# A change to a kernel

A Trainium2 kernel in raw Bass. Each change is traced through the code before it is run; then its result is given, and at the end why.

## The inputs

The reference program's inputs, by name, type and shape:

~~~text
x: float32 [128, 32, 128]
itok_B_0_8: int32 [128]
itok_B_0_2: int32 [128]
L0_cond_W1: float32 [10, 128, 32]
L0_cond_b1: float32 [10, 32]
L0_cond_W2: float32 [10, 32, 128]
L0_cond_b2: float32 [10, 128]
L0_cond_gamma: float32 [10, 128]
L0_cond_beta: float32 [10, 128]
L0_ffn_w_gate: float32 [512, 128]
L0_ffn_w_up: float32 [512, 128]
L0_ffn_w_down: float32 [128, 512]
L1_cond_wi: float32 [5, 128, 512]
L1_cond_wo: float32 [5, 512, 128]
L1_cond_swi: float32 [2, 128, 512]
L1_cond_swo: float32 [2, 512, 128]
L1_cond_g1: float32 [384, 128]
L1_cond_g2: float32 [128, 3]
L1_ffn_ln1_g: float32 [128]
L1_ffn_ln1_b: float32 [128]
L1_ffn_w_qkv: float32 [128, 384]
L1_ffn_b_qkv: float32 [384]
L1_ffn_w_o: float32 [128, 128]
L1_ffn_b_o: float32 [128]
L1_ffn_ln2_g: float32 [128]
L1_ffn_ln2_b: float32 [128]
L1_ffn_gate_w: float32 [128, 8]
L1_ffn_gate_b: float32 [8]
L1_ffn_W1: float32 [8, 128, 512]
L1_ffn_b1: float32 [8, 512]
L1_ffn_W2: float32 [8, 512, 128]
L1_ffn_b2: float32 [8, 128]
~~~

## The kernel

This version passes the check below. Parts that the changes do not touch are left out, as marked.

~~~python
from collections import namedtuple
from contextlib import ExitStack
import numpy as np
import concourse.bass as bass
from concourse import mybir
F32 = mybir.dt.float32
F32R = mybir.dt.float32r
BF16 = mybir.dt.bfloat16
I32 = mybir.dt.int32
ALU = mybir.AluOpType
ACT = mybir.ActivationFunctionType
AX = mybir.AxisListType.X
P = 128
B, S, D = 128, 32, 128
T = B * S
LANG, AD = 10, 32
LA = LANG * AD
INNER = 512
TYPES, NSH = 5, 2
H, DK = 16, 8
E = 8
FF = 512
KF = FF // P
# ... lines 24 to 26 left out
BT = P // S
TT = (B + TYPES * (BT - 1)) // BT
# ... lines 29 to 34 left out
AT = (2 * AB * SB * P - E * (P - 1)) // P
AT -= AT % XR
EB = ET - AT
ROWS = E * T + E * P
RW = D + 2
# ... lines 40 to 45 left out
B_SWI = 2 * TYPES * KF
# ... lines 47 to 50 left out
MAGIC = 1.5 * 2.0 ** 23
OFF = -1.0e30
EPS = 1e-5
HG = H // 4
GW = D // HG
NT = T // P
LO = 32
# ... lines 58 to 60 left out
def adaln_ffn_moe_kernel(nc, a, out):
    ctx = ExitStack()
    def sb(name, shape, dt=F32, stack=None):
        return (stack or ctx).enter_context(nc.sbuf_tensor(name, shape, dt))
    def pb(name, shape, dt=F32, stack=None):
        return (stack or ctx).enter_context(nc.psum_tensor(name, shape, dt))
    def sem(name, stack=None):
        if name in kept:
            return kept[name]
        handle = sems[-1].enter_context(nc.semaphore(name))
        numbers.append(handle.num)
        return handle
# ... lines 73 to 77 left out
    with ctx:
# ... lines 79 to 81 left out
        ident = sb("ident", [P, P])
        tri = sb("tri", [P, P])
        ones = sb("ones", [P, P])
        hmask = sb("hmask", [P, HG])
        low_part = sb("low_part", [P, 1])
        type_slot = sb("type_slot", [P, S], I32)
        type_of_tile = sb("type_of_tile", [1, TT], I32)
# ... lines 89 to 91 left out
        x1_dram = nc.dram_tensor("x1_dram", (T, D), F32, kind="Internal").ap()
        xs_dram = nc.dram_tensor("xs_dram", (TT * P, D), F32, kind="Internal").ap()
        eo_dram = nc.dram_tensor("eo_dram", (TT * P, D), F32, kind="Internal").ap()
        v_dram = nc.dram_tensor("v_dram", (T, D), F32, kind="Internal").ap()
        rows_dram = nc.dram_tensor("rows_dram", (ROWS, RW), F32, kind="Internal").ap()
# ... lines 97 to 129 left out
        b1, b2, ln2 = sb("b1", [E * KF, P]), sb("b2", [P, E * D]), sb("ln2", [P, 2])
        bT = sb("p_bT", [P, E * KF])
        cws = sb("cws", [P, NSH * KF, 2, D], F32R)
        cwo = sb("cwo", [P, NSH * KF, D])
        with ExitStack() as cond:
            cwt = sb("cwt", [P, B_SWI, D], stack=cond)
# ... lines 136 to 138 left out
            trashi = sb("p_trashi", [P, XR, TAG], I32, cond)
            prep = Prepared(*(rowT, spread, tile_of, none, half, vs, x10, wraw, wgm, lng, lnb, bcol, bqk, bkm, bvr, bv, quad, wo,
                      bo, g1, g2, gT, gw, gwm, gbias, gb2, c, wide, base, trash, part, idt, trib, oneb, run, trashi, bT))
            with ExitStack() as layer0:
                x1 = sb("x1", [P, S, D], stack=layer0)
                w1 = sb("w1a", [P, LA], stack=layer0)
                w2 = sb("w2a", [P, 3, D], stack=layer0)
                bias1 = sb("bias1", [P, LA], F32R, layer0)
                tab = sb("tab", [P, 3, D], F32R, layer0)
                lang1h = sb("lang1h", [P, B], F32R, layer0)
                gb = sb("gb", [P, 2, D], stack=layer0)
                wgq = sb("wgq", [P, INNER], BF16, layer0)
                wuq = sb("wuq", [P, INNER], BF16, layer0)
                wdq = sb("wdq", [P, KF, D], BF16, layer0)
# ... lines 153 to 164 stand in the diff
        biases = (b1, b2, ln2, sb("w2", [P, E * FF]), sb("w1", [P, E * FF]))
        layer_one(nc, a, sb, pb, sem, ident, ones, hmask, type_slot, x1t, eo_dram, v_dram, rows_dram, y_dram,
                  cws, cwo, prep, expert_of_tile, row_of_tile, row_low, row_high, biases)
        combine(nc, sb, sem, x1t, y_dram, out)
def carry(eng, signal):
    eng.wait_ge(signal, 1)
def after(eng, signal, value):
    if not (isinstance(value, int) and value <= 0):
        eng.wait_ge(signal, value)
def rolled(eng, step, tiles, unroll, drain, tail=1, head=1):
    for t in range(head * unroll):
        step(t // unroll, t, t % unroll)
    rounds = tiles // unroll
    with eng.Fori(head, rounds - tail) as n:
        for c in range(unroll):
            step(n, unroll * n + c, c)
    for t in range(tiles - tail * unroll, tiles + drain):
        step(t // unroll, t, t % unroll)
def behind(n, t, c, lag, unroll):
    return n + (c - lag) // unroll, t - lag, (c - lag) % unroll
# ... lines 185 to 191 stand in the diff
        bhi = sb("s_bhi", [2 * LO, LA], F32R, st)
# ... lines 193 to 229 stand in the diff
            def _(sp):
                sp.dma_start(consts[:], a["consts"]).then_inc(ld_c, 16)
                sp.dma_start(x1[:, 0:SB, :], a["x"][:, 0:SB, :]).then_inc(x_loaded[0], 16)
                sp.dma_start(w1[:], a["W1"]).then_inc(w_loaded, 16)
# ... lines 234 to 246 stand in the diff
                    act.dma_start(braw[r:r + LANG, :], a["b1"].to_broadcast([LANG, LA])).then_inc(ld_t, 16)
                    act.dma_start(traw[r:r + LANG, :, :], a["tab"]).then_inc(ld_t, 16)
                for q in range(1, NB):
                    act.dma_start(x1[:, q * SB:(q + 1) * SB, :], a["x"][:, q * SB:(q + 1) * SB, :])\
                       .then_inc(x_loaded[q], 16)
            @block.gpsimd
            def _(pool):
                pool.memset(zero[:], 0.0).then_inc(cleared, 1)
                pool.memset(braw[:], 0.0)
                pool.memset(traw[:], 0.0).then_inc(cleared, 1)
                pool.wait_ge(ld_t, 16 * 5)
                for n, r in enumerate((0, LO)):
                    v = braw[r:r + LO, :].rearrange("p (l c) -> p l c", l=LANG)
                    pool.affine_select(out=v, in_=v, compare_op=ALU.is_equal, fill=OFF if n == 0 else 0.0, base=0,
                                       pattern=[[-1, LANG], [0, AD]], channel_multiplier=1).then_inc(diag, 1)
                    pool.wait_ge(diag, n + 1)
            @block.vector
            def _(dve):
                done = [0]
                def link(ins):
                    done[0] += 1
                    ins.then_inc(step, 1)
                    dve.wait_ge(step, done[0])
                nc.vector.memset(w2[KT[-1][1]:P, len(KT) - 1, :], 0.0)
                dve.wait_ge(ld_c, 16)
                nc.vector.tensor_copy(ident[:], consts[:, C_I:C_T])
                nc.vector.tensor_copy(tri[:], consts[:, C_T:C_1])
# ... lines 274 to 302 stand in the diff
                nc.vector.tensor_copy(thi[:], traw[0:2 * LO])
                nc.vector.tensor_copy(tab[2 * LO:P], traw[2 * LO:P])
                nc.vector.tensor_copy(bias1[2 * LO:P, :], braw[2 * LO:P, :])
                nc.vector.tensor_copy(lang1h[2 * LO:P, :], braw[2 * LO:P, 0:B])
                dve.wait_ge(diag, 2)
                link(nc.vector.tensor_copy(bhi[:], braw[0:2 * LO, :]))
                nc.vector.tensor_copy(tab[0:LO], thi[0:LO].bitcast(F32))
                nc.vector.tensor_copy(bias1[0:LO, :], bhi[0:LO, :].bitcast(F32))
# ... lines 311 to 345 stand in the diff
        y = sb("l_y", [P, 2, SB, D], stack=st)
        bs = sb("l_bs", [P, SB, 6], stack=st)
        mv = sb("l_mv", [P, SB, 2], stack=st)
        ve = sb("l_ve", [P, SB], stack=st)
        rs = sb("l_rs", [P, SB], stack=st)
        half = sb("l_half", [P, SB], stack=st)
        nm = sb("l_nm", [P, SB, D], stack=st)
        ng = sb("l_ng", [P, SB, D], stack=st)
# ... lines 354 to 361 left out
        g = sb("l_g", [P, 2, INNER], stack=st)
        m = sb("l_m", [P, 2, 2, INNER], stack=st)
        mq = sb("l_mq", [P, 2, INNER], stack=st)
# ... lines 365 to 375 left out
        pu = pb("l_pu", [P, INNER], stack=st)
        pm = pb("l_pm", [P, INNER], stack=st)
        po = pb("l_po", [P, 2, D], stack=st)
        raw_loaded = sem("l_raw_loaded", st)
        sent = sem("b_sent", st)
        x1_stored, wo_loaded = sem("l_x1_stored", st), sem("l_wo_loaded", st)
# ... lines 382 to 384 left out
        s_ = {n: sem("l_" + n, st) for n in names}
        (x_turned, xT_made, z_made, hid_made, a_made, aT_made, a_turned, y_made, stats, mv_made, ve_made, rs_made,
         nm_made, ng_made, nrm_made, amx_made, sc_made, qs_made, xq_made, xq_turned, xqT_made, g_prod, u_prod, g_made, m_made,
         am_made, sc2_made, qs2_made, mq_made, m_turned, mqT_made, o_made, x1_made, parted, halfed,
         magic_made, hid_padded) = (s_[n] for n in names)
        def block_ok(b):
            return 0 <= b < NB
        def pair_ok(p):
            return 0 <= p < NP2
        with nc.Block(no_gpsimd_drain=True) as block:
            @block.tensor
# ... lines 396 to 401 stand in the diff
                        pe.wait_ge(*turns_free[0])
                    after(pe, z_made, NK * (b - 1))
                    for u in range(SB):
                        last = nc.tensor.transpose(turns[:, u, :], x1[:, b * SB + u, :], ident[:])
                    last.then_inc(x_turned, 1)
                    turns_free[0] = (xT_made, b + 1)
                def first(b, k):
                    o, m_ = KT[k]
# ... lines 410 to 412 left out
                    nc.tensor.matmul(z[0:m_, :], w1[:, o:o + m_], xT[:, b % 2], start=True, stop=False)
                    nc.tensor.matmul(z[0:m_, :], bias1[:, o:o + m_], lang1h[:, None, :].to_broadcast([P, SB, B]),
                                     start=False, stop=True).then_inc(z_made, 1)
                def second(b):
# ... lines 417 to 419 left out
                    nc.tensor.matmul(pa[:], tab[:, 2, :], lang1h[:, None, :].to_broadcast([P, SB, B]),
# ... lines 421 to 426 left out
                def turn_back(b):
# ... lines 428 to 430 left out
                    for u in range(SB):
                        last = nc.tensor.transpose(turns[:, u, :], aT[:, u * B:(u + 1) * B], ident[:])
                    last.then_inc(a_turned, 1)
                    turns_free[0] = (y_made, b + 1)
                def turn_rows(b):
                    pe.wait_ge(xq_made, b + 1)
                    if turns_free[0]:
                        pe.wait_ge(*turns_free[0])
                    for u in range(SB):
                        last = nc.tensor.transpose(turns[:, u, :], xq[:, u, :], ident[:])
                    last.then_inc(xq_turned, 1)
                    turns_free[0] = (xqT_made, b + 1)
# ... lines 443 to 448 stand in the diff
                    after(pe, m_made, s)
                    nc.tensor.matmul(pu[:], xqT[:, b % 2, c], wuq[:], start=True, stop=True).then_inc(u_prod, 1)
                def turn_inner(p):
                    for n, dst in enumerate((pm, pa)):
                        pe.wait_ge(mq_made, 2 * p + n + 1)
                        if n == 0:
                            after(pe, mqT_made, 2 * p - 1)
                        elif pa_free[0]:
                            pe.wait_ge(*pa_free[0])
                        for k in range(KF):
                            last = nc.tensor.transpose(dst[:, k * P:(k + 1) * P], mq[:, n, k * P:(k + 1) * P], ident[:])
                        last.then_inc(m_turned, 1)
                    pa_free[0] = (mqT_made, 2 * p + 2)
                def down(p):
                    pe.wait_ge(mqT_made, 2 * p + 2)
                    after(pe, x1_made, p)
                    for n in range(2):
                        for k in range(KF):
                            last = nc.tensor.matmul(po[:, n, :], mqT[:, n, k * P:(k + 1) * P], wdq[:, k, :],
                                                    start=(k == 0), stop=(k == KF - 1))
                    last.then_inc(o_made, 1)
# ... lines 470 to 475 stand in the diff
                        second(i + 2)
                    if block_ok(i):
                        up(2 * i, 1)
                    if block_ok(i + 2):
                        turn_back(i + 2)
                    if block_ok(i + 3):
                        first(i + 3, 0)
# ... lines 483 to 502 left out
            def _(act):
# ... lines 504 to 512 left out
                def sums(b):
# ... lines 514 to 533 left out
                def inner_turned(p):
                    for n, src in enumerate((pm, pa)):
# ... lines 536 to 538 left out
                        act.activation(mqT[:, n, :], src[:], ACT.Copy, bias=-MAGIC).then_inc(mqT_made, 1)
                act.dma_start(rows_dram.rearrange("(p a r) d -> p a (r d)", p=P, r=ZW // RW),
                              zero[:, None, :].to_broadcast([P, ROWS * RW // (P * ZW), ZW])).then_inc(slots_cleared, 16)
# ... lines 542 to 571 left out
            def _(dve):
                def residual(b):
                    dve.wait_ge(a_turned, b + 1)
                    after(dve, nm_made, b - 1)
                    nc.vector.tensor_tensor(y[:, b % 2], turns[:], x1[:, b * SB:(b + 1) * SB, :], ALU.add).then_inc(y_made, 1)
# ... lines 577 to 588 left out
                def rows(b):
                    dve.wait_ge(nrm_made, b + 1)
                    nc.vector.tensor_reduce(amx[:], nrm[:, b % 2], AX, ALU.max, apply_absolute_value=True).then_inc(amx_made, 1)
# ... lines 592 to 594 left out
                    nc.vector.reciprocal(qs[:], sc[:]).then_inc(qs_made, 1)
# ... lines 596 to 604 left out
                def inner(p, n):
# ... lines 606 to 609 left out
                    nc.vector.scalar_tensor_tensor(m[:, p % 2, n, :], pu[:], su[:, (s // SB) % 2, s % SB:s % SB + 1],
                                                   g[:, n, :], ALU.mult, ALU.mult).then_inc(m_made, 1)
                def scales(p):
                    dve.wait_ge(m_made, 2 * p + 2)
                    nc.vector.tensor_reduce(am2[:], m[:, p % 2], AX, ALU.max, apply_absolute_value=True).then_inc(am_made, 1)
                    dve.wait_ge(am_made, p + 1)
                    nc.vector.tensor_scalar(sc2[:], am2[:], 1e-5, 1.0 / 127.0, ALU.max, ALU.mult).then_inc(sc2_made, 1)
                    dve.wait_ge(sc2_made, p + 1)
                    nc.vector.reciprocal(qs2[:, p % 2, :], sc2[:]).then_inc(qs2_made, 1)
                    nc.vector.tensor_scalar(sd[:, p % 2, :], sc2[:], wsc[:, 2:3], 127.0, ALU.mult, ALU.mult)
                def outer(p):
                    dve.wait_ge(o_made, p + 1)
                    for n in range(2):
                        v = x1[:, 2 * p + n, :]
                        last = nc.vector.scalar_tensor_tensor(v, po[:, n, :], sd[:, p % 2, n:n + 1], v, ALU.mult, ALU.add)
# ... lines 625 to 630 stand in the diff
                    if block_ok(i + 1):
                        rows(i + 1)
                    if block_ok(i + 2):
                        residual(i + 2)
                    if block_ok(i):
                        inner(2 * i, 1)
                    if block_ok(i + 2):
                        statistics(i + 2)
# ... lines 639 to 648 left out
            def _(sp):
                def store(b):
                    sp.wait_ge(x1_made, 2 * b + 2)
                    sp.dma_start(x1_dram.rearrange("(b s) d -> b s d", b=B)[:, b * SB:(b + 1) * SB, :],
                                 x1[:, b * SB:(b + 1) * SB, :]).then_inc(x1_stored, 16)
                sp.dma_start(raw[:], a["cw"][:, B_SWI:B_SWO, :]).then_inc(raw_loaded, 16)
                sp.dma_start(cwo[:], a["cw"][:, B_SWO:CB, :]).then_inc(wo_loaded, 16)
                sp.dma_start(cwt[:], a["cw"][:, 0:B_SWI, :]).then_inc(wo_loaded, 16)
# ... lines 657 to 672 left out
            def _(pool):
# ... lines 674 to 691 left out
                def part(n):
                    c = slice(n * KF, (n + 1) * KF)
                    pool.wait_ge(raw_loaded, 16)
                    pool.tensor_copy(cws[:, c, 0], raw[:, c]).then_inc(parted, 1)
                    pool.wait_ge(parted, 2 * n + 1)
                    pool.tensor_tensor(cws[:, c, 1], raw[:, c], cws[:, c, 0].bitcast(F32), ALU.subtract).then_inc(parted, 1)
                def scatter(p):
# ... lines 699 to 701 left out
                    for s in (2 * p, 2 * p + 1):
                        pool.indirect_dma_start(xs_dram, bass.IndirectOffsetOnAxis(ap=type_slot[:, s:s + 1], axis=0),
                                                x1[:, s, :], None).then_inc(sent, 16)
                pool.memset(half[:], -0.5).then_inc(halfed, 1)
                pool.wait_ge(halfed, 1)
                pool.wait_ge(rows_cleared, 16)
# ... lines 708 to 717 left out
                pool.wait_ge(sent, 16 * S)
def typed_experts(nc, sb, pb, sem, ident, ones, tri, hmask, low_part, type_slot, type_of_tile, x1_dram, x1t, xs_dram, eo_dram,
# ... lines 720 to 723 left out
    with ExitStack() as st:
# ... lines 725 to 733 left out
        offs = sb("e_offs", [P, P], stack=st)
# ... lines 735 to 745 left out
        py = [pb(f"e_py{q}", [P, 512], stack=st) for q in range(2)]
        loaded = [sem(f"e_loaded{q}", st) for q in range(U)]
        w_held = sem("e_w_held", st)
        stored = [sem(f"e_stored{q}", st) for q in range(R)]
        x_turned, xT_made, a_summed, c_summed, a_made, c_made, y_summed, y_made = (
            sem("e_" + n, st) for n in ("x_turned", "xT_made", "a_summed", "c_summed", "a_made", "c_made", "y_summed", "y_made"))
        names = ("part_made spread_made gslot_made g_turned g_high g_low rows_summed lnb_made offs_made wg_made b_summed bnat_made "
                 "b_turned b_made trash_made wide_made g_z gh_made g_summed halfed ones_made xt_loaded").split()
        s_ = {n: sem("e_" + n, st) for n in names}
        (part_made, spread_made, gslot_made, g_turned, g_high, g_low, rows_summed, lnb_made, offs_made, wg_made, b_summed, bnat_made,
         b_turned, b_made, trash_made, wide_made, g_z, gh_made, g_summed, halfed, ones_made, xt_loaded) = (s_[n] for n in names)
        with nc.Block(no_gpsimd_drain=True) as block:
            @block.sync
            def _(sp):
                for q in range(U):
                    sp.dma_start(xs[:, q], xs_dram[q * P:(q + 1) * P, :]).then_inc(loaded[q], 16)
                def step(n, t, c):
                    if within(t + U, TT):
                        sp.wait_ge(x_turned, t + 1)
                        sp.dma_start(xs[:, c], xs_dram[bass.ds((t + U) * P, P), :]).then_inc(loaded[c], 16)
# ... lines 766 to 773 left out
                for q in range(R):
                    sp.wait_ge(stored[q], 16 * (TT // R))
# ... lines 776 to 785 left out
            def _(pe):
                held = {}
                def gate_first():
                    pe.wait_ge(a_made, TT)
                    pe.wait_ge(c_made, TT)
# ... lines 791 to 804 left out
                def sums_of_biases():
                    pe.wait_ge(xT_made, TT)
# ... lines 807 to 809 left out
                    pe.wait_ge(y_made, TT)
# ... lines 811 to 816 left out
                    nc.tensor.matmul(py[0][:, 2 * D:2 * D + E], offs[:], gw[:], start=True, stop=True).then_inc(b_summed, 1)
# ... lines 818 to 824 left out
                def turn(n, t, c):
# ... lines 826 to 828 left out
                    nc.tensor.transpose(pT[q][:, 0:P], xs[:, c], ident[:]).then_inc(x_turned, 1)
# ... lines 830 to 851 left out
                nc.tensor.transpose(py[0][:, 0:B], x10[:], ident[:]).then_inc(g_turned, 1)
# ... lines 853 to 855 left out
                def step(n, t, c):
# ... lines 857 to 871 left out
            def _(act):
# ... lines 873 to 877 left out
                def hold(n, t, c):
# ... lines 879 to 881 left out
                    act.activation(to, w1[:, bass.ds(e * KF, KF), :], ACT.Copy).then_inc(w_held, 1)
# ... lines 883 to 892 left out
                def step(n, t, c):
# ... lines 894 to 906 left out
            def _(dve):
# ... lines 908 to 917 left out
                def step(n, t, c):
# ... lines 919 to 922 left out
                def constants_made():
# ... lines 924 to 926 left out
                    nc.vector.tensor_copy(slotf[:], type_slot[:, 0:1]).then_inc(part_made, 1)
                    nc.vector.tensor_copy(lnb2[:], lnb[:].to_broadcast([P, 2]))
                    nc.vector.tensor_copy(lnbc[:], lnb[:].to_broadcast([P, P])).then_inc(lnb_made, 1)
                    dve.wait_ge(part_made, 2)
                    nc.vector.tensor_copy(spread[:].rearrange("p (k s) -> p k s", k=BT),
                                          quarter[:, :, None].to_broadcast([P, BT, S])).then_inc(spread_made, 1)
                    nc.vector.tensor_scalar(gslot[:], tile_of[:], slotf[:, 0:1], None, ALU.mult).then_inc(gslot_made, 1)
                    nc.vector.tensor_copy(offs[:], gbc[:, 1:2].to_broadcast([P, P])).then_inc(offs_made, 1)
# ... lines 935 to 945 left out
                    nc.vector.tensor_scalar(wide[:], c[:, C_W:C_O], -1.0, float(E), ALU.mult, ALU.add).then_inc(wide_made, 1)
                    dve.wait_ge(trash_made, 1)
                    nc.vector.tensor_scalar(part[:], trash[:, 0:1], -float(2 * T), None, ALU.add).then_inc(trash_made, 1)
# ... lines 949 to 952 left out
                    for k in range(2):
                        nc.vector.tensor_scalar(place[:, k:k + 1], part[:], float(NT), float(k * T), ALU.mult, ALU.add).then_inc(trash_made, 1)
# ... lines 955 to 958 left out
                nc.vector.tensor_tensor(xl[:], py[0][:, 0:B], xh[:].bitcast(F32), ALU.subtract).then_inc(g_low, 1)
# ... lines 960 to 973 left out
def layer_one(nc, a, sb, pb, sem, ident, ones, hmask, type_slot, x1t, eo_dram, v_dram, rows_dram, y_dram,
# ... lines 975 to 981 left out
    with ExitStack() as st:
        b1, b2, gbc, ew2, ew1 = biases
# ... lines 984 to 1025 left out
        both = sb("u_both", [P, SB, E], BF16, st)
# ... lines 1027 to 1029 left out
        slotw = sb("u_slotw", [P, 2, SB], stack=st)
        dl, ex, ex1 = (sb("u_" + n, [P, SB], stack=st) for n in ("dl", "ex", "ex1"))
        count, lens, endt, rend = (sb("u_" + n, [P, E], stack=st) for n in ("count", "lens", "endt", "rend"))
# ... lines 1033 to 1035 left out
        cnti = sb("u_cnti", [P, E], I32, st)
        cnts = sb("u_cnts", [P, E], I32, st)
        past, gaps, rises = (sb("u_" + n, [P, E - 1, EB], stack=st) for n in ("past", "gaps", "rises"))
        totile, gsum, rowf, rsum, over, room = (sb("u_" + n, [P, EB], stack=st) for n in
                                                ("totile", "gsum", "rowf", "rsum", "over", "room"))
# ... lines 1041 to 1056 left out
        py = pb("u_py", [P, W], stack=st)
# ... lines 1058 to 1065 left out
        s_ = {n: sem("u_" + n, st) for n in names}
# ... lines 1067 to 1074 left out
        o_ = {n: sem("u_" + n, st) for n in once}
        (e0_loaded, g_summed, gT_made, g_first, gr_made, g_second, gate_step, ge_made, gwts_made, wtok_summed, wtok_made,
         end_step, late_loaded, exp_ready) = (o_[n] for n in once)
        eo_loaded = [sem(f"u_eo_loaded{q}", st) for q in range(2)]
        sent = [sem(f"u_sent{q}", st) for q in range(RB)]
        v_loaded = [sem(f"v_loaded{q}", st) for q in range(VU)]
        v_sent = [sem(f"v_sent{q}", st) for q in range(XR)]
        (v_held, v_turned, vxT_made, va_summed, vc_summed, va_made, vc_made, vy_summed, vbw_made, vto_made, vy_made, early_step,
         dealt) = (sem(n, st) for n in "v_held v_turned vxT_made va_summed vc_summed va_made vc_made vy_summed vbw_made vto_made "
                   "vy_made u_early_step u_dealt".split())
        C_W, C_O, C_T = 0, E, 2 * E
        FIRST, LAST = -4, NB + 6
# ... lines 1087 to 1106 left out
        with nc.Block(no_gpsimd_drain=True) as block:
            @block.sync
            def _(sp):
# ... lines 1110 to 1119 left out
                def load_row(t):
# ... lines 1121 to 1131 left out
                    sp.dma_start(vx[t % VU][:], rows_dram[bass.ds(o, P), :]).then_inc(v_loaded[t % VU], 16)
# ... lines 1133 to 1148 left out
            def _(pool):
                pool.indirect_dma_start(eo[:, 0, 0, :], None, eo_dram,
                                        bass.IndirectOffsetOnAxis(ap=type_slot[:, 0:1], axis=0)).then_inc(e0_loaded, 16)
# ... lines 1152 to 1282 left out
            def _(pe):
# ... lines 1284 to 1287 left out
                def gate(i, n):
                    if i != -1:
                        return
                    if n == 0:
                        pe.wait_ge(e0_loaded, 16)
                        nc.tensor.transpose(pe_[:, 0:B], eo[:, 0, 0, :], ident[:]).then_inc(g_summed, 1)
# ... lines 1294 to 1313 left out
                def first(i, m, k):
# ... lines 1315 to 1320 left out
                    nc.tensor.matmul(z[:], cws[:, w, 1], xh[:, i % 2], start=False, stop=True).then_inc(z_made, 1)
# ... lines 1322 to 1376 left out
                def attend(i):
                    pe.wait_ge(ptT_made, HG * i + HG)
                    pe.wait_ge(vs_loaded, 16 * HG * (i + 1))
# ... lines 1380 to 1429 left out
                def turn_row(t):
# ... lines 1431 to 1435 left out
                    nc.tensor.transpose(pv(t)[:, 0:P], vx[t % VU][:, 0:D], ident[:]).then_inc(v_turned, 1)
# ... lines 1437 to 1901 left out
            def _(dve):
                def weights(i):
                    if i != -1:
                        return
                    def linked(ins):
                        done[0] += 1
                        ins.then_inc(gate_step, 1)
                        dve.wait_ge(gate_step, done[0])
                    done = [0]
# ... lines 1911 to 1917 left out
                    nc.vector.tensor_tensor(gwts[:], tile_of[:, :, None].to_broadcast([P, NT, 3]),
                                            wgt[:, None, :].to_broadcast([P, NT, 3]), ALU.mult).then_inc(gwts_made, 1)
                    dve.wait_ge(wtok_summed, 1)
                    nc.vector.tensor_copy(wtok[:].rearrange("p t j -> p (t j)"), pgh[1][:, 0:3 * NT]).then_inc(wtok_made, 1)
                def low(i):
                    dve.wait_ge(xh_made, i + 1)
                    nc.vector.tensor_tensor(xl[:, i % 2], pt_[:], xh[:, i % 2].bitcast(F32), ALU.subtract).then_inc(xl_made, 1)
# ... lines 1925 to 1961 left out
                def value_rows(i):
                    dve.wait_ge(v_summed, i + 1)
                    after(dve, v_stored, 16 * i)
                    nc.vector.tensor_tensor(vtok[:], pe_[:].rearrange("p (u d) -> p u d", u=SB),
                                            bv[:, None, :].to_broadcast([P, SB, D]), ALU.add).then_inc(vtok_made, 1)
                def maxima(i, g):
# ... lines 1968 to 1971 left out
                    nc.vector.tensor_reduce(mx[:, e % 2], z, AX, ALU.max).then_inc(mx_made, 1)
                    dve.wait_ge(mx_made, e + 1)
                    after(dve, p_made, e - 1)
                    nc.vector.tensor_tensor(sm[:, e % 2].rearrange("p (h k) -> p h k", k=S), z,
                                            mx[:, e % 2, :, None].to_broadcast([P, H, S]), ALU.subtract).then_inc(sub_made, 1)
                def divided(i, h):
# ... lines 1978 to 1980 left out
                    nc.vector.reciprocal(ri[:, h], z[:, :, :, GW:GW + HG]).then_inc(ri_made, 1)
# ... lines 1982 to 2014 left out
                def gate(i):
                    dve.wait_ge(summed, i + 1)
                    nc.vector.tensor_tensor(lb[:], pf[:, 0:SB * E].rearrange("p (u e) -> p u e", e=E),
                                            gb2[:, None, :].to_broadcast([P, SB, E]), ALU.add).then_inc(l_made, 1)
                def choose(i):
# ... lines 2020 to 2028 left out
                    nc.vector.tensor_tensor(dl[:], top[:, :, 1], top[:, :, 0], ALU.subtract).then_inc(dl_made, 1)
# ... lines 2030 to 2037 left out
                def place(i):
# ... lines 2039 to 2043 left out
                    nc.vector.tensor_tensor(rank[:], pp.rearrange("p (u e) -> p u e", e=E),
                                            run[:, None, :].to_broadcast([P, SB, E]), ALU.add).then_inc(ranked, 1)
                    dve.wait_ge(w1_step, i + 1)
                    nc.vector.reciprocal(row[:, q, 0, :, D + 1], ex1[:]).then_inc(weighed, 1)
# ... lines 2048 to 2060 left out
                def link(ins, signal, done):
                    done[0] += 1
                    ins.then_inc(signal, 1)
                    dve.wait_ge(signal, done[0])
                def deal_early(i, n):
                    if i != AB + 2:
                        return
                    lines = [1, E - 1, AT]
# ... lines 2069 to 2098 left out
                def deal(n):
                    done = ends
                    lines = [P, E - 1, EB]
# ... lines 2102 to 2342 left out
def constants():
    p = np.arange(P)
    f = np.float32
    parts = [np.eye(P, dtype=f), (p[:, None] < p[None, :]).astype(f), np.ones((P, P), f),
             ((p[:, None] // DK) % HG == np.arange(HG)[None, :]).astype(f), (p[:, None] % LO).astype(f),
             np.tile(np.arange(TYPES, dtype=f), (P, 1)), np.tile(np.arange(S, dtype=f), (P, 1)),
             np.tile(BT * np.arange(TT, dtype=f), (P, 1))]
    return np.ascontiguousarray(np.concatenate(parts, axis=1))
def route_constants():
    f = np.float32
    parts = [E - np.arange(E, dtype=f), T * np.arange(E, dtype=f), P * np.arange(ET, dtype=f)]
    return np.ascontiguousarray(np.tile(np.concatenate(parts), (P, 1)))
# ... lines 2355 to 2417 left out
~~~

## The check

Each version is built for the chip and then run in the instruction-level simulator with its race detector on. The run must end, and the outputs must be finite and agree with the reference within bounds. A version can fail by a data race, a semaphore race, a deadlock, NaN or inf, wrong values, a read of memory that it has not written, or a refusal by the build. The simulator fills memory that was never written with NaN and refuses most reads of bytes that still belong to an earlier tile.

## Change 1, to the kernel above

~~~diff
--- before.py
+++ after.py
@@ -153,12 +153,17 @@
                 wsc = sb("wsc", [P, 3], stack=layer0)
                 KT = [(0, P), (P, P), (2 * P, LA - 2 * P)]
                 zero = sb("zero", [P, ZW], stack=layer0)
+                consts = sb("s_consts", [P, 3 * P + HG + 1 + TYPES + S + TT], stack=layer0)
+                ffw = sb("s_ffw", [P, 3, INNER], stack=layer0)
+                ty = sb("s_ty", [P, 1], I32, layer0)
                 x_loaded = [sem(f"x_loaded{q}") for q in range(NB)]
                 w_loaded, rows_cleared = sem("w_loaded"), sem("rows_cleared")
+                ty_loaded, ffw_loaded = sem("ty_loaded"), sem("ffw_loaded")
                 setup(nc, a, sb, pb, sem, x1, ident, tri, ones, hmask, low_part, type_slot, type_of_tile, xs_dram,
-                      w1, w2, bias1, tab, lang1h, gb, wgq, wuq, wdq, wsc, KT, zero, x_loaded, w_loaded, rows_cleared)
-                layer_zero(nc, a, sb, pb, sem, x1, ident, w1, w2, bias1, tab, lang1h, gb, KT, wgq, wuq, wdq, wsc,
-                           type_slot, xs_dram, x1_dram, rows_dram, zero, cwt, cws, cwo, b1, b2, ln2, prep, x_loaded, w_loaded, rows_cleared)
+                      w1, w2, bias1, tab, lang1h, gb, consts, ffw, ty, KT, zero, x_loaded, w_loaded, rows_cleared, ty_loaded, ffw_loaded)
+                layer_zero(nc, a, sb, pb, sem, x1, ident, w1, w2, bias1, tab, lang1h, gb, KT, wgq, wuq, wdq, wsc, ones, tri, consts, ffw, ty, type_of_tile,
+                           type_slot, xs_dram, x1_dram, rows_dram, zero, cwt, cws, cwo, b1, b2, ln2, prep, x_loaded, w_loaded, rows_cleared,
+                           ty_loaded, ffw_loaded)
             typed_experts(nc, sb, pb, sem, ident, ones, tri, hmask, low_part, type_slot, type_of_tile, x1_dram, x1t, xs_dram, eo_dram,
                           cwt[:, 0:B_WO], cwt[:, B_WO:B_SWI], cws, cwo, b1, ln2, prep)
         reuse_semaphores()
@@ -185,7 +190,7 @@
 def within(t, tiles):
     return not isinstance(t, int) or 0 <= t < tiles
 def setup(nc, a, sb, pb, sem, x1, ident, tri, ones, hmask, low_part, type_slot, type_of_tile, xs_dram,
-          w1, w2, bias1, tab, lang1h, gb, wgq, wuq, wdq, wsc, KT, zero, x_loaded, w_loaded, rows_cleared):
+          w1, w2, bias1, tab, lang1h, gb, consts, ffw, ty, KT, zero, x_loaded, w_loaded, rows_cleared, ty_loaded, ffw_loaded):
     with ExitStack() as st:
         braw = sb("s_braw", [P, LA], stack=st)
         traw = sb("s_traw", [P, 3, D], stack=st)
@@ -193,37 +198,9 @@
         thi = sb("s_thi", [2 * LO, 3, D], F32R, st)
         ids = sb("s_ids", [2 * LO, B], I32, st)
         idf = sb("s_idf", [2 * LO, B], stack=st)
-        ty = sb("s_ty", [P, 1], I32, st)
-        tyf = sb("s_tyf", [P, 1], stack=st)
-        consts = sb("s_consts", [P, 3 * P + HG + 1 + TYPES + S + TT], stack=st)
-        ffw = sb("s_ffw", [P, 3, INNER], stack=st)
-        tot = sb("s_tot", [P, 3], stack=st)
-        msc = sb("s_msc", [P, 3], stack=st)
-        inv = sb("s_inv", [P, 3], stack=st)
-        rnd = sb("s_rnd", [P, 3, INNER], stack=st)
-        t1h = sb("s_t1h", [P, TYPES], stack=st)
-        cnt = sb("s_cnt", [P, TYPES], stack=st)
-        cnti = sb("s_cnti", [P, TYPES], I32, st)
-        cnts = sb("s_cnts", [P, TYPES], I32, st)
-        padf = sb("s_padf", [P, TYPES], stack=st)
-        endt = sb("s_endt", [P, TYPES], stack=st)
-        offs = sb("s_offs", [P, TYPES], stack=st)
-        slot = sb("s_slot", [P, TYPES], stack=st)
-        slotw = sb("s_slotw", [P, TYPES], stack=st)
-        slot1 = sb("s_slot1", [P, 1], stack=st)
-        row1 = sb("s_row1", [P, 1], stack=st)
-        tslot = sb("s_tslot", [P, S], stack=st)
-        past = sb("s_past", [1, TYPES - 1, TT], stack=st)
-        totile = sb("s_totile", [1, TT], stack=st)
-        ps = pb("s_ps", [P, 512], stack=st)
-        ps2 = pb("s_ps2", [P, 512], stack=st)
-        ps3 = pb("s_ps3", [P, 512], stack=st)
         ps4 = pb("s_ps4", [P, 512], stack=st)
-        ld_ty = sem("ld_ty", st)
-        ld_t, ld_f, ld_c = (sem(n, st) for n in ("ld_t", "ld_f", "ld_c"))
-        cleared, diag, sums, means, tabs, ranks, ty1h, step, gbd = (
-            sem("s_" + n, st) for n in
-            ("cleared", "diag", "sums", "means", "tabs", "ranks", "ty1h", "step", "gbd"))
+        ld_t, ld_c = (sem(n, st) for n in ("ld_t", "ld_c"))
+        cleared, diag, tabs, step, gbd = (sem("s_" + n, st) for n in ("cleared", "diag", "tabs", "step", "gbd"))
         C_I, C_T, C_1, C_H, C_M, C_P, C_S, C_J = np.cumsum([0, P, P, P, HG, 1, TYPES, S]).tolist()
         with nc.Block(no_gpsimd_drain=True) as block:
             @block.sync
@@ -234,13 +211,13 @@
                 for k, (o, n) in enumerate(KT):
                     sp.dma_start(w2[0:n, k, :], a["W2"][o:o + n, :]).then_inc(w_loaded, 16)
                 for n, name in enumerate(("w_gate", "w_up", "w_down")):
-                    sp.dma_start(ffw[:, n, :], a[name]).then_inc(ld_f, 16)
+                    sp.dma_start(ffw[:, n, :], a[name]).then_inc(ffw_loaded, 16)
                 sp.wait_ge(cleared, 1)
                 sp.dma_start(xs_dram.rearrange("(p j) d -> p j d", p=P), zero[:, None, 0:D].to_broadcast([P, TT, D]))\
                     .then_inc(rows_cleared, 16)
             @block.scalar
             def _(act):
-                act.dma_start(ty[:], a["types"]).then_inc(ld_ty, 16)
+                act.dma_start(ty[:], a["types"]).then_inc(ty_loaded, 16)
                 act.dma_start(ids[:], a["langs"].to_broadcast([2 * LO, B])).then_inc(ld_t, 16)
                 act.wait_ge(cleared, 2)
                 for r in (0, LO):
@@ -274,29 +251,6 @@
                 nc.vector.tensor_copy(hmask[:], consts[:, C_H:C_M])
                 nc.vector.tensor_copy(low_part[:], consts[:, C_M:C_P])
                 link(nc.vector.tensor_copy(ones[:], consts[:, C_1:C_H]))
-                dve.wait_ge(ld_ty, 16)
-                link(nc.vector.tensor_copy(tyf[:], ty[:]))
-                nc.vector.tensor_scalar(t1h[:], consts[:, C_P:C_S], tyf[:, 0:1], None, ALU.is_equal).then_inc(ty1h, 1)
-                dve.wait_ge(ranks, 1)
-                link(nc.vector.tensor_scalar(cnt[:], ps2[:, 0:TYPES], float(BT - 1), None, ALU.add))
-                link(nc.vector.tensor_copy(cnti[:], cnt[:]))
-                link(nc.vector.tensor_scalar(cnts[:], cnti[:], 2, 2, ALU.logical_shift_right, ALU.logical_shift_left))
-                link(nc.vector.tensor_copy(padf[:], cnts[:]))
-                link(nc.vector.tensor_copy(endt[:, 0:1], padf[:, 0:1]))
-                for n in range(1, TYPES):
-                    link(nc.vector.tensor_tensor(endt[:, n:n + 1], endt[:, n - 1:n], padf[:, n:n + 1], ALU.add))
-                link(nc.vector.tensor_tensor(offs[:], endt[:], padf[:], ALU.subtract))
-                link(nc.vector.tensor_tensor(slot[:], offs[:], ps3[:, 0:TYPES], ALU.add))
-                link(nc.vector.tensor_tensor(slotw[:], slot[:], t1h[:], ALU.mult))
-                link(nc.vector.tensor_reduce(slot1[:], slotw[:], AX, ALU.add))
-                link(nc.vector.tensor_scalar(row1[:], slot1[:], float(S), None, ALU.mult))
-                link(nc.vector.tensor_scalar(tslot[:], consts[:, C_S:C_J], row1[:, 0:1], None, ALU.add))
-                nc.vector.tensor_copy(type_slot[:], tslot[:])
-                lines = [1, TYPES - 1, TT]
-                link(nc.vector.tensor_tensor(past[:], consts[0:1, None, C_J:C_J + TT].to_broadcast(lines),
-                                             endt[0:1, 0:TYPES - 1, None].to_broadcast(lines), ALU.is_ge))
-                link(nc.vector.tensor_reduce(totile[0:1, :], past[0:1, :, :].rearrange("p n j -> p j n"), AX, ALU.add))
-                link(nc.vector.tensor_copy(type_of_tile[0:1, :], totile[0:1, :]))
                 dve.wait_ge(ld_t, 16 * 5)
                 link(nc.vector.tensor_copy(idf[:], ids[:]))
                 nc.vector.tensor_scalar(lang1h[0:2 * LO, :], idf[:], consts[0:2 * LO, C_M:C_P], None, ALU.is_equal)
@@ -311,35 +265,42 @@
                 nc.vector.tensor_tensor(tab[LO:2 * LO], traw[LO:2 * LO], thi[LO:2 * LO].bitcast(F32), ALU.subtract)
                 nc.vector.tensor_tensor(bias1[LO:2 * LO, :], braw[LO:2 * LO, :], bhi[LO:2 * LO, :].bitcast(F32),
                                         ALU.subtract).then_inc(tabs, 1)
-                dve.wait_ge(ld_f, 16 * 3)
-                nc.vector.tensor_reduce(tot[:], ffw[:], AX, ALU.add, apply_absolute_value=True).then_inc(sums, 1)
-                dve.wait_ge(means, 1)
-                link(nc.vector.tensor_scalar(msc[:], ps[:, 0:3], 1.0 / (D * INNER), 1e-5, ALU.mult, ALU.max))
-                link(nc.vector.tensor_scalar(wsc[:], msc[:], 1.0 / 127.0, None, ALU.mult))
-                link(nc.vector.reciprocal(inv[:], msc[:]))
-                for n in range(3):
-                    link(nc.vector.tensor_scalar(rnd[:, n, :], ffw[:, n, :], inv[:, n:n + 1], MAGIC, ALU.mult, ALU.add))
-                link(nc.vector.tensor_scalar(rnd[:], rnd[:], MAGIC - 1.0, MAGIC + 1.0, ALU.max, ALU.min))
-                for n, q in enumerate((wgq[:], wuq[:], wdq[:].rearrange("p k d -> p (k d)"))):
-                    link(nc.vector.tensor_scalar(q, rnd[:, n, :], MAGIC, None, ALU.subtract))
                 dve.wait_ge(gbd, 1)
                 link(nc.vector.tensor_copy(gb[:], ps4[:, 0:2 * D].rearrange("p (n d) -> p n d", n=2)))
             @block.tensor
             def _(pe):
-                pe.wait_ge(ty1h, 1)
-                nc.tensor.matmul(ps2[:, 0:TYPES], ones[:], t1h[:], start=True, stop=True)
-                nc.tensor.matmul(ps3[:, 0:TYPES], tri[:], t1h[:], start=True, stop=True).then_inc(ranks, 1)
                 pe.wait_ge(tabs, 1)
                 nc.tensor.matmul(ps4[:, 0:2 * D], lang1h[:], tab[:, 0:2, :], start=True, stop=True).then_inc(gbd, 1)
-                pe.wait_ge(sums, 1)
-                nc.tensor.matmul(ps[:, 0:3], ones[:], tot[:], start=True, stop=True).then_inc(means, 1)
-def layer_zero(nc, a, sb, pb, sem, x1, ident, w1, w2, bias1, tab, lang1h, gb, KT, wgq, wuq, wdq, wsc,
-               type_slot, xs_dram, x1_dram, rows_dram, zero, cwt, cws, cwo, b1, b2, ln2, prep, x_loaded, w_loaded, rows_cleared):
+def layer_zero(nc, a, sb, pb, sem, x1, ident, w1, w2, bias1, tab, lang1h, gb, KT, wgq, wuq, wdq, wsc, ones, tri, consts, ffw, ty, type_of_tile,
+               type_slot, xs_dram, x1_dram, rows_dram, zero, cwt, cws, cwo, b1, b2, ln2, prep, x_loaded, w_loaded, rows_cleared,
+               ty_loaded, ffw_loaded):
     NK = len(KT)
     NP2 = S // 2
     FIRST, LAST = -4, NB
     with ExitStack() as st:
         slots_cleared = sem("slots_cleared", st)
+        sums, means, ranks, ty1h, step = (sem("q_" + n, st) for n in ("sums", "means", "ranks", "ty1h", "step"))
+        ffw_made = sem("ffw_made", st)
+        C_P, C_S, C_J = np.cumsum([3 * P + HG + 1, TYPES, S]).tolist()
+        tyf = sb("s_tyf", [P, 1], stack=st)
+        tot = sb("s_tot", [P, 3], stack=st)
+        msc = sb("s_msc", [P, 3], stack=st)
+        inv = sb("s_inv", [P, 3], stack=st)
+        rnd = sb("s_rnd", [P, 3, INNER], stack=st)
+        t1h = sb("s_t1h", [P, TYPES], stack=st)
+        cnt = sb("s_cnt", [P, TYPES], stack=st)
+        cnti = sb("s_cnti", [P, TYPES], I32, st)
+        cnts = sb("s_cnts", [P, TYPES], I32, st)
+        padf = sb("s_padf", [P, TYPES], stack=st)
+        endt = sb("s_endt", [P, TYPES], stack=st)
+        offs = sb("s_offs", [P, TYPES], stack=st)
+        slot = sb("s_slot", [P, TYPES], stack=st)
+        slotw = sb("s_slotw", [P, TYPES], stack=st)
+        slot1 = sb("s_slot1", [P, 1], stack=st)
+        row1 = sb("s_row1", [P, 1], stack=st)
+        tslot = sb("s_tslot", [P, S], stack=st)
+        past = sb("s_past", [1, TYPES - 1, TT], stack=st)
+        totile = sb("s_totile", [1, TT], stack=st)
         xT = sb("l_xT", [P, 2, W], stack=st)
         hid = sb("l_hid", [P, 2, 3, W], stack=st)
         aT = sb("l_aT", [P, W], stack=st)
@@ -396,6 +357,14 @@
             def _(pe):
                 turns_free = [None]
                 pa_free = [None]
+                def prepared(i):
+                    if i != FIRST + 1:
+                        return
+                    pe.wait_ge(ty1h, 1)
+                    nc.tensor.matmul(po[:, 0, 0:TYPES], ones[:], t1h[:], start=True, stop=True)
+                    nc.tensor.matmul(po[:, 0, LO:LO + TYPES], tri[:], t1h[:], start=True, stop=True).then_inc(ranks, 1)
+                    pe.wait_ge(sums, 1)
+                    nc.tensor.matmul(po[:, 1, 0:3], ones[:], tot[:], start=True, stop=True).then_inc(means, 1)
                 def turn_x(b):
                     pe.wait_ge(x_loaded[b], 16)
                     if turns_free[0]:
@@ -443,6 +412,8 @@
                 def up(p, n):
                     s = 2 * p + n
                     b, c = s // SB, slice((s % SB) * D, (s % SB + 1) * D)
+                    if s == 0:
+                        pe.wait_ge(ffw_made, 3)
                     pe.wait_ge(xqT_made, b + 1)
                     after(pe, g_made, s)
                     nc.tensor.matmul(pg[:], xqT[:, b % 2, c], wgq[:], start=True, stop=True).then_inc(g_prod, 1)
@@ -470,6 +441,7 @@
                 pe.wait_ge(w_loaded, 16 * 4)
                 pe.wait_ge(hid_padded, 1)
                 for i in range(FIRST, LAST + 1):
+                    prepared(i)
                     if block_ok(i):
                         up(2 * i, 0)
                     if block_ok(i + 2):
@@ -625,6 +597,45 @@
                     last.then_inc(x1_made, 1)
                 nc.vector.memset(hid[KT[-1][1]:P, :, NK - 1, :], 0.0).then_inc(hid_padded, 1)
                 nc.vector.memset(magic[:], MAGIC).then_inc(magic_made, 1)
+                done = [0]
+                def link(ins):
+                    done[0] += 1
+                    ins.then_inc(step, 1)
+                    dve.wait_ge(step, done[0])
+                dve.wait_ge(ty_loaded, 16)
+                link(nc.vector.tensor_copy(tyf[:], ty[:]))
+                nc.vector.tensor_scalar(t1h[:], consts[:, C_P:C_S], tyf[:, 0:1], None, ALU.is_equal).then_inc(ty1h, 1)
+                dve.wait_ge(ffw_loaded, 16 * 3)
+                nc.vector.tensor_reduce(tot[:], ffw[:], AX, ALU.add, apply_absolute_value=True).then_inc(sums, 1)
+                dve.wait_ge(ranks, 1)
+                link(nc.vector.tensor_scalar(cnt[:], po[:, 0, 0:TYPES], float(BT - 1), None, ALU.add))
+                link(nc.vector.tensor_copy(cnti[:], cnt[:]))
+                link(nc.vector.tensor_scalar(cnts[:], cnti[:], 2, 2, ALU.logical_shift_right, ALU.logical_shift_left))
+                link(nc.vector.tensor_copy(padf[:], cnts[:]))
+                link(nc.vector.tensor_copy(endt[:, 0:1], padf[:, 0:1]))
+                for n in range(1, TYPES):
+                    link(nc.vector.tensor_tensor(endt[:, n:n + 1], endt[:, n - 1:n], padf[:, n:n + 1], ALU.add))
+                link(nc.vector.tensor_tensor(offs[:], endt[:], padf[:], ALU.subtract))
+                link(nc.vector.tensor_tensor(slot[:], offs[:], po[:, 0, LO:LO + TYPES], ALU.add))
+                link(nc.vector.tensor_tensor(slotw[:], slot[:], t1h[:], ALU.mult))
+                link(nc.vector.tensor_reduce(slot1[:], slotw[:], AX, ALU.add))
+                link(nc.vector.tensor_scalar(row1[:], slot1[:], float(S), None, ALU.mult))
+                link(nc.vector.tensor_scalar(tslot[:], consts[:, C_S:C_J], row1[:, 0:1], None, ALU.add))
+                nc.vector.tensor_copy(type_slot[:], tslot[:])
+                lines = [1, TYPES - 1, TT]
+                link(nc.vector.tensor_tensor(past[:], consts[0:1, None, C_J:C_J + TT].to_broadcast(lines),
+                                             endt[0:1, 0:TYPES - 1, None].to_broadcast(lines), ALU.is_ge))
+                link(nc.vector.tensor_reduce(totile[0:1, :], past[0:1, :, :].rearrange("p n j -> p j n"), AX, ALU.add))
+                link(nc.vector.tensor_copy(type_of_tile[0:1, :], totile[0:1, :]))
+                dve.wait_ge(means, 1)
+                link(nc.vector.tensor_scalar(msc[:], po[:, 1, 0:3], 1.0 / (D * INNER), 1e-5, ALU.mult, ALU.max))
+                link(nc.vector.tensor_scalar(wsc[:], msc[:], 1.0 / 127.0, None, ALU.mult))
+                link(nc.vector.reciprocal(inv[:], msc[:]))
+                for n in range(3):
+                    link(nc.vector.tensor_scalar(rnd[:, n, :], ffw[:, n, :], inv[:, n:n + 1], MAGIC, ALU.mult, ALU.add))
+                link(nc.vector.tensor_scalar(rnd[:], rnd[:], MAGIC - 1.0, MAGIC + 1.0, ALU.max, ALU.min))
+                for n, q in enumerate((wgq[:], wuq[:], wdq[:].rearrange("p k d -> p (k d)"))):
+                    nc.vector.tensor_scalar(q, rnd[:, n, :], MAGIC, None, ALU.subtract).then_inc(ffw_made, 1)
                 for i in range(FIRST, LAST + 1):
                     if block_ok(i):
                         inner(2 * i, 0)
~~~

### Trace

1. The hunks, in order.
 - Caller: `consts`, `ffw` and `ty` move to the `layer0` stack. Semaphores `ty_loaded` and `ffw_loaded` are new, and the argument lists change.
 - `setup` signature and allocations: the scratch for routing and quantising leaves, as do PSUM `ps`, `ps2` and `ps3`. `ps4` stays. `ld_ty`, `ld_f`, `sums`, `means`, `ranks` and `ty1h` leave.
 - `setup` sync and scalar queues: the `ffw` loads signal `ffw_loaded` and the `ty` load signals `ty_loaded`.
 - `setup` vector and tensor blocks: type routing, FFN weight quantising and three matmuls are removed.
 - `layer_zero` allocations: the scratch reappears. Semaphores `q_sums`, `q_means`, `q_ranks`, `q_ty1h`, `q_step` and `ffw_made` are new.
 - `layer_zero` tensor: `prepared(i)` writes `po[:, 0, 0:5]`, `po[:, 0, 32:37]` and `po[:, 1, 0:3]`. `up` waits for `ffw_made` at 3.
 - `layer_zero` vector: the removed work stands before the loop and reads those parts of `po`.

2. Are the DMA loads still waited for before use? `consts` is filled under `ld_c`, and `setup`'s vector block still has `dve.wait_ge(ld_c, 16)`. `ty` gets 16 on `ty_loaded`, and the new code waits with `dve.wait_ge(ty_loaded, 16)` before `tensor_copy(tyf[:], ty[:])`. `ffw` gets three increments of 16, and `dve.wait_ge(ffw_loaded, 16 * 3)` needs the full 48. All three buffers outlive `setup`, since they stand on `layer0`. A DMA still in flight at the end of `setup` therefore lands in live memory. This closes.

3. Do the semaphore names clash? `setup` makes `s_step` and `layer_zero` makes `q_step`, so the two `done = [0]` counters count separate handles. `link` starts from 0 on a fresh semaphore. `ffw_made` gets one increment from each of three quantising instructions, 3 in all, which matches `pe.wait_ge(ffw_made, 3)`.

4. Can the tensor and vector engines wait on each other for ever? The vector queue issues `hid_padded`, `magic_made`, then `ty1h`, then `sums`, and only then waits for `ranks`. The tensor queue waits for `w_loaded` at 64 and `hid_padded` at 1, then runs i = -4. There `prepared` returns, and `block_ok` fails for i, i+2 and i+3; of the steps in view none runs.
 At i = -3, `prepared` comes first: wait `ty1h`, two matmuls, `ranks`, wait `sums`, third matmul, `means`. The vector engine has issued both `ty1h` and `sums` before its wait, so both are met. The part of the loop at lines 483 to 502 is left out, so whatever i = -4 does with `turn_x(0)` is not seen. Its first call waits only for `x_loaded[0]` while `turns_free[0]` is None. No cycle appears in the printed lines.

5. Is `wgq` read too early? `up(0, 0)` has `s == 0` and waits for `ffw_made` at 3, which covers `wgq`, `wuq` and `wdq`. Later `up` and `down` follow on the tensor queue. `wsc` is written by a linked instruction and read on the vector engine in `scales`. This closes.

6. Is `type_slot` ordered before its reader in the same block? `nc.vector.tensor_copy(type_slot[:], tslot[:])` carries no increment, and the end of `setup`'s block no longer stands between. The reader is `scatter(p)`, whose waits at lines 699 to 701 are left out. It reads `x1[:, s, :]`, final only after `x1_made`, which a later vector instruction increments. The Trainium skill's VectorE page gives that queue as strict FIFO, and several linked steps stand between. If the hidden wait is on `x1_made`, this is covered; the lines in view do not settle it.

7. Are the new operands legal? `prepared` writes fp32 columns of PSUM from fp32 `ones`, `tri`, `t1h` and `tot`, the same operands as the removed matmuls. The vector reads take at most one PSUM input: `slot` uses `offs` in SBUF and `po` in PSUM. `LO` is 32, so columns 0 to 4 and 32 to 36 of `po[:, 0]` do not overlap.
 Each of the three matmuls has `start=True`. The Trainium skill's PSUM page says such a matmul clears the written bits of its bank and leaves data alone. No group is accumulating across them, so the values stay right.

8. Now the bank. `ps`, `ps2` and `ps3` were `[P, 512]` fp32, 2 KiB each, so a bank apiece. `po` is `[P, 2, D]`, 2 * 128 * 4 = 1024 bytes, so all three results fall in one 1 KiB tensor. Following 2 KiB tensors, `pu`, `pm` and their like, it sits within one bank unless its start is unusual.
 Is the third matmul ordered against the vector reads of the first two? The tensor side is:
 `...tri[:], t1h[:], ...).then_inc(ranks, 1)`, then `pe.wait_ge(sums, 1)`, then `matmul(po[:, 1, 0:3], ones[:], tot[:], ...)`.
 The vector side is:
 `tensor_reduce(tot[:], ffw[:], ...).then_inc(sums, 1)`, then `dve.wait_ge(ranks, 1)`, then `tensor_scalar(cnt[:], po[:, 0, 0:TYPES], ...)`.
 The matmul needs only `sums`, and the read needs only `ranks`. The vector engine's next wait on the tensor engine, `means`, comes after `cnt` and after the read of `po[:, 0, LO:LO + TYPES]`. Nothing makes the matmul wait for `cnt`, and nothing makes `cnt` wait for the matmul.

9. Could timing hide it? Suppose `ranks` is at 1 before the reduce ends. Then the end of the reduce releases both sides at once: the matmul and the `cnt` read start together. Suppose instead the reduce ends first. Then the tensor engine goes straight from the second matmul to the third, while `ranks` releases the `cnt` read. In both orders the two accesses run close together with no semaphore between. They span all 128 partitions, so they share every quadrant.
 The PSUM page states that a TensorE write and a VectorE read of one bank and quadrant at once collide even when the columns are disjoint, and that a guard must go by bank and not by address. Before the change the third result sat in `ps`, away from `ps2` and `ps3`, so the same lack of order did no harm.

10. Later use of `po`: `down(0)` needs `mqT_made` at 2, behind `up`, behind `ffw_made`, behind the last `po` read. That closes.

11. Space: `consts`, `ffw` and `rnd` now live through `layer_zero`. The total cannot be formed from the printed lines.

12. Weighing: the unordered PE write and vector reads in the one bank of `po` follow from the printed waits on every schedule. The open points (`type_slot`, space) are only possible. The forecast is a failure as a PSUM bank conflict between the `means` matmul and the reads of the rank results, provided the detector judges by bank.

Verdict before the run: it fails with a data race (chance of passing: 24 in 100).

### Result

The version failed with a data race.

~~~text
PsumBankConflict: PSUM bank conflict (core 0): PE WRITE(l_po) and the earlier DVE READ(l_po) both use PSUM bank 7, partitions 0-31, and nothing orders them: the earlier instruction is DVE instruction #24 and engine PE is only synchronized with DVE instructions through #23.
Prior Instruction I-1336 : DVE TensorScalarPtr wait:S[q_ranks]>=1 out=[dt.float32@s_cnt_set:[[5, 128], [1, 5]]] in=[dt.float32@l_po_set:[[256, 128], [1, 5]], 3] op0=AluOpType.add reverse0=False op1=AluOpType.bypass reverse1=False apply_transpose=False is_tensor_scalar_addr=False is_scalar_tensor_tensor=False is_tensor_tensor_scan=False negate_second_output=False  update:S[q_step]++1
Current Instruction I-156 :  PE Matmult wait:S[q_sums]>=1 out=[dt.float32@l_po_set+128:[[256, 128], [1, 3]]] in=[dt.float32@s_tot_set:[[3, 128], [1, 3]], dt.float32@ones_set:[[128, 128], [1, 128]]] start_tensor_calc=True stop_tensor_calc=True tile_size=(128, 128) tile_position=(0, 0)  update:S[q_means]++1
~~~

## Trying a fix

Step 8 found this fault: I-156 is the `means` matmul, and I-1336, DVE instruction #24, is the `cnt` read; PE is synchronized only through #23. The repair needs every `po` write ahead of `ranks`, which also covers the `slot` read without a new semaphore.

~~~diff
--- before.py
+++ after.py
@@ -361,9 +361,9 @@
                     if i != FIRST + 1:
                         return
+                    pe.wait_ge(sums, 1)
+                    nc.tensor.matmul(po[:, 1, 0:3], ones[:], tot[:], start=True, stop=True).then_inc(means, 1)
                     pe.wait_ge(ty1h, 1)
                     nc.tensor.matmul(po[:, 0, 0:TYPES], ones[:], t1h[:], start=True, stop=True)
                     nc.tensor.matmul(po[:, 0, LO:LO + TYPES], tri[:], t1h[:], start=True, stop=True).then_inc(ranks, 1)
-                    pe.wait_ge(sums, 1)
-                    nc.tensor.matmul(po[:, 1, 0:3], ones[:], tot[:], start=True, stop=True).then_inc(means, 1)
                 def turn_x(b):
                     pe.wait_ge(x_loaded[b], 16)
~~~

`ranks` now comes from the last of the three matmuls, so each vector read of `po` follows all three writes. The vector queue signals `ty1h` and `sums` before it waits for `ranks`, so no cycle arises, and counts and space stay unchanged. Later clears of written bits leave the `means` data alone. The hidden wait of `scatter` on `type_slot` remains the main risk; a wait on `x1_made` is likely there, so a pass is expected. Chance of passing: 85 in 100.

The patched version passed the check.

The pass confirms that putting the `means` matmul ahead of the one that signals `ranks` cures the conflict; the patched version was not run on a chip. Nothing of the change is undone, but the rank matmuls now wait for `sums`, so their overlap with the reduce is given up. The word "needs" in the try is too strong: in place of the patch, moving the reduce behind the linked `slot` instruction would also order the pair (not run). Added to the patch, that move would deadlock, since the tensor queue would wait for `sums` before it signals `ranks`. The wait of `scatter` remains a guess at left-out lines.

## Why change 1 failed

The deciding rule, on the Trainium skill's PSUM page, goes by bank and quadrant, not by address. In the original, `sums` followed the linked reads of `ps2` and `ps3`, and the results lay in separate full-bank tensors. The move lost both protections.

On a chip, overlapping accesses would raise `PSUM_COLLISION` and mostly give the reader wrong data, by the same page (not run).

The trace in hindsight. Step 8 decided it.

Step 9 is false where it says of the old code "the same lack of order did no harm". There the reduce that signals `sums` came after the linked reads of `ps2` and `ps3`, so the third matmul was ordered behind them.

Step 6 names the wrong page in "VectorE page gives that queue as strict FIFO"; the TensorE and PSUM pages say so.

Step 8's one-bank placement rested partly on left-out PSUM allocations; the message confirms it. Steps 6 and 11 left the `type_slot` order and space open. The patched version leaves both unchanged, and its pass shows that neither fails this check.

To carry over. When PSUM results come to share a bank, or an instruction that signals is moved across a wait, check that accesses by two different engines to the same bank and quadrant are ordered, even at other columns.
